# A change to a kernel

A Trainium2 kernel in Tile for eight cores. Each change is traced through the code before it is run; then its result is given, and at the end why.

## The inputs

From the reference program:

~~~python
kernel_name = 'mk_seq_preln_d2_jaxref_r8_9f8cfd'
~~~

The reference program's inputs, by name, type and shape, before any split over the cores:

~~~text
L0_attn_x: bfloat16 [4, 512, 256]
L0_attn_q_kernel: bfloat16 [16, 256, 128]
L0_attn_kv_kernel: bfloat16 [2, 8, 256, 128]
L0_attn_out_kernel: bfloat16 [16, 128, 256]
L0_attn_q_norm_scale: bfloat16 [128]
L0_attn_k_norm_scale: bfloat16 [128]
L0_ffn_gate_w: bfloat16 [16, 256]
L0_ffn_w1: bfloat16 [16, 352, 256]
L0_ffn_w2: bfloat16 [16, 256, 176]
L0_ffn_shared_w1: bfloat16 [704, 256]
L0_ffn_shared_w2: bfloat16 [256, 352]
L1_attn_Wq: bfloat16 [256, 256]
L1_attn_Wk: bfloat16 [256, 256]
L1_attn_Wv: bfloat16 [256, 256]
L1_attn_Wo: bfloat16 [256, 256]
L1_attn_bo: bfloat16 [256]
L1_ffn_w1: bfloat16 [1024, 256]
L1_ffn_b1: bfloat16 [1024]
L1_ffn_w2: bfloat16 [256, 1024]
L1_ffn_b2: bfloat16 [256]
~~~

## The kernel

This version passes the check below. Parts that the changes do not touch are left out, as marked.

~~~python
import math
import ml_dtypes
import numpy as np
from concourse import bass, mybir
from concourse.libnrt import get_dma_mask_from_physical, logical_to_physical_core_id
BF, F16, F32, I32 = mybir.dt.bfloat16, mybir.dt.float16, mybir.dt.float32, mybir.dt.int32
ACT = mybir.ActivationFunctionType
ALU = mybir.AluOpType
AX = mybir.AxisListType
POOL = mybir.EngineType.Pool
ALL = [list(range(8))]
CORES = ("core_a", "core_b", "hbm")
ATTN_SCALE = 0.08838834764831845
SET_EXP, SET_LN_EXP, SET_GELU, SET_SILU = 0, 6, 10, 18
SUM_LO, SUM_HI = 1e-30, 1e30
# ... lines 16 to 57 left out
def kernel(tc, ins, outs):
    nc = tc.nc
    ins = {k: v[:] for k, v in ins.items()}
    V, S, G, P, SY = nc.vector, nc.scalar, nc.gpsimd, nc.tensor, nc.sync
# ... lines 62 to 68 left out
    with contextlib.ExitStack() as st:
# ... lines 70 to 72 left out
        sp = st.enter_context(tc.sbuf_pool(name="small", bufs=4))
# ... lines 74 to 89 left out
        ident16, cosT, sinT = big16[:, 0:128], big16[:, 128:640], big16[:, 640:1152]
# ... lines 91 to 93 left out
        S.dma_start(out=big16[:, 0:128], in_=big16_d[:, 0:128])
# ... lines 95 to 97 left out
        SY.dma_start(out=xin[:, 0:2], in_=xdt[:, 0:2])
        SY.dma_start(out=xin[:, 2:4], in_=xdt[:, 2:4])
        SY.dma_start(out=wk[:], in_=kvd[0].rearrange("n (p k) h -> p n k h", k=2))
        SY.dma_start(out=wq[:], in_=ins["L0_attn_q_kernel"].rearrange("n (p k) h -> p n k h", k=2))
        SY.dma_start(out=big16[:, 128:1152], in_=big16_d[:, 128:1152])
        SY.dma_start(out=wv[:], in_=kvd[1].rearrange("n (p k) h -> p n k h", k=2))
        SY.dma_start(out=big[:, 0:512], in_=big_d[:, 0:512])
# ... lines 105 to 111 left out
        SY.dma_start(out=nat1[96:128, :, 2, :], in_=sw1[bass.ds(pid * 32, 32)])
# ... lines 113 to 119 left out
        SY.dma_start(out=nat2[:, :, 352:384], in_=sw2[:, :, bass.ds(pid * 32, 32)])
        f1n = T0([128, 256], BF, "f1n")
        SY.dma_start(out=f1n[:], in_=ins["L1_ffn_w1"])
        f2n = T0([128, 2, 128], BF, "f2n")
        SY.dma_start(out=f2n[:], in_=ins["L1_ffn_w2"].rearrange("(k p) f -> p k f", p=128))
        natc = T0([128, 2, 256], BF, "natc")
        SY.dma_start(out=natc[0:96], in_=sw1[256:352])
        natc2 = T0([128, 2, 96], BF, "natc2")
        SY.dma_start(out=natc2[:], in_=sw2[:, :, 256:352])
        gwn = T0([16, 256], BF, "gwn")
        SY.dma_start(out=gwn[:], in_=ins["L0_ffn_gate_w"])
        wo = T0([128, 8, 256], BF, "wo")
        SY.dma_start(out=wo[:], in_=ins["L0_attn_out_kernel"].rearrange("n h d -> h n d"))
        xown = T([128, 2, 256], BF, "xown")
        SY.dma_start(out=xown[:], in_=xd[bass.ds(half * 256, 256)].rearrange("(t p) d -> p t d", p=128))
        l1w = T([128, 4, 2, 256], BF, "l1w")
        for i, nm in enumerate(("L1_attn_Wq", "L1_attn_Wk", "L1_attn_Wv")):
            SY.dma_start(out=l1w[:, i], in_=ins[nm].rearrange("(p k) c -> p k c", k=2))
        SY.dma_start(out=l1w[:, 3], in_=ins["L1_attn_Wo"].rearrange("(k p) c -> p k c", p=128))
        SY.dma_start(out=big[:, 512:1024], in_=big_d[:, 512:1024])
        sel = T([128, 25 * 128], BF, "sel")
        brow = T([128, 1024], BF, "brow")
        ones1 = T([128, 256], BF, "ones1")
        G.memset(ones1[:], 1.0)
        onesf = T([128, 128], F32, "onesf")
# ... lines 145 to 155 left out
        SY.dma_start(out=sel[0:17, :], in_=sel_d[:, :])
        SY.dma_start(out=brow[0:1, :], in_=ins["L1_ffn_b1"].unsqueeze(0))
        bob2 = T([128, 2, 256], BF, "bob2")
        SY.dma_start(out=bob2[:, 0, :], in_=ins["L1_attn_bo"].unsqueeze(0).to_broadcast([128, 256]))
        SY.dma_start(out=bob2[:, 1, :], in_=ins["L1_ffn_b2"].unsqueeze(0).to_broadcast([128, 256]))
        va = T([128, 4, 4, 129], F16, "va")
        G.memset(va[:, :, :, 128:129], 1.0)
        every = T([128, 8, 2822], BF, "every")
# ... lines 164 to 176 left out
        thr = T([128, 2, 2], F32, "thr")
        x1 = T([128, 2, 256], F32, "x1")
        x2 = T([128, 2, 256], F32, "x2")
        xlT = T([128, 2, 256], F16, "xlT")
        xpT = T([128, 2, 256], F16, "xpT")
        with tc.psum_pool(name="ps0", bufs=1, reuse_waits="tile") as ps0, tc.sbuf_pool(name="w0", bufs=2, reuse_waits="tile") as wp:
            def pt(shape, dt, tag, bufs=1):
                return ps0.tile(shape, dt, name=tag, tag=tag, bufs=bufs)
# ... lines 185 to 196 left out
            def TB(e, i, c):
                col = (0, 1, 0, 2)[c]
                src = sinT if c >= 2 else cosT
# ... lines 200 to 204 left out
            def AR(e, n):
                for s in range(2):
                    if n < 2:
                        V.tensor_copy(wkr[:, n, s], wk[:, 2 * n : 2 * n + 2, :, 64 * s : 64 * s + 64].rearrange("p i k c -> p k i c"))
                    else:
                        n0 = 4 * ((n - 2) // 2) + n % 2
                        V.tensor_copy(wqr[:, n - 2, s], wq[:, n0 : n0 + 3 : 2, :, 64 * s : 64 * s + 64].rearrange("p i k c -> p k i c"))
            def PJ(e, n, s):
# ... lines 213 to 217 left out
            def CP(e, n, s):
                S.copy(first(("qs", n), [128, 2, 512], F16, 4)[:, s, :], tl["pj", n][:, s, :])
            def SQ(e, n, s):
# ... lines 221 to 227 left out
            def RU(e, n):
                gi, dst = rot(n)
                V.tensor_tensor(dst, tl["qs", n][:], tabs[:, gi, 0:2, :], op=ALU.mult)
            def RW(e, n):
                gi, dst = rot(n)
                for s in range(2):
                    V.tensor_tensor(first(("w", n), [128, 2, 512], F16, 4)[:, 1 - s, :], tl["qs", n][:, s, :], tabs[:, gi, 2 + s, :], op=ALU.mult)
            def RA(e, n):
                gi, dst = rot(n)
                V.tensor_tensor(dst, dst, tl["w", n][:], op=ALU.add)
            def SSK(e, n):
# ... lines 239 to 242 left out
            def RK(e, n):
# ... lines 244 to 246 left out
            def SS(e, n):
# ... lines 248 to 250 left out
            def LN(e, n):
                S.activation(tl["ss", n][:], tl["ss", n][:], ACT.Ln, bias=epst[:, 1:2])
            def EX(e, n):
                tl["r", n] = wp.tile([128, 512], F16, name="r", bufs=2)
                S.activation(tl["r", n][:], tl["ss", n][:], ACT.Exp, scale=-0.5)
            def QS(e, n):
                dst = qT[:, n - 2]
                V.tensor_tensor(dst, dst, tl["r", n][:].unsqueeze(1).to_broadcast([128, 2, 512]), op=ALU.mult)
            def VP(e, j):
# ... lines 260 to 262 left out
            def VC(e, j):
# ... lines 264 to 273 left out
            def WT(e, b):
# ... lines 275 to 277 left out
            def WC(e, b):
                n = len(blocks[8 * b : 8 * b + 8])
                S.copy(slot[:, b * 1024 : b * 1024 + n * 128], tl["wt", b][:, 0:n, :].rearrange("p a b -> p (a b)"))
            def LW(e):
# ... lines 282 to 289 left out
            def LC(e):
                tp = tl["lw"]
# ... lines 292 to 294 left out
            def WS(e, c):
# ... lines 296 to 304 left out
            def BC(e):
                with tc.collective(replica_groups=ALL, shared_outs=[every[:]], sems=1) as cc:
                    (recv,) = cc.sems
                    inc = cc.remote_dma_broadcast_einops(every[:], slot[:], remote_sem=recv, repeat="R p f -> S p R f")
                    cc.wait_inc(recv, inc, acquire=[every[:]])
            def SC(e, kp, j):
# ... lines 311 to 317 left out
            def XP(e, kp, j, i):
                nq = 256 if j < 3 else 128
                S.activation(PT[:, 2 * kp + i, j, :, 0:nq], tl["sc", kp, j][:, i, :, 0:nq], ACT.Exp, scale=rk[:, kp * 8 + j * 2 + i : kp * 8 + j * 2 + i + 1])
            def MK(e, kp, j, i):
# ... lines 322 to 324 left out
            def PV(e, kp, t, i):
# ... lines 326 to 331 left out
            def RC(e, kp, t, i):
                g = 2 * kp + i
                V.reciprocal(rca[:, t * 8 + 2 * g : t * 8 + 2 * g + 2], tl["o", t, g][:, :, 128])
            def EN(e, kp, t, i):
                g = 2 * kp + i
                rc = rca[:, t * 8 + 2 * g : t * 8 + 2 * g + 2]
                V.tensor_tensor(enc[:, t, 2 * g : 2 * g + 2, :], tl["o", t, g][:, :, 0:128], rc.unsqueeze(2).to_broadcast([128, 2, 128]), op=ALU.mult)
            def ET(e, a, t):
                tl["et", a, t] = pt([128, 4, 128], F16, "a", 4)
                for n in range(4):
                    P.transpose(tl["et", a, t][:, n, :], enc[:, t, 4 * a + n, :], ident16)
            def EC(e, a, t):
                (S.copy if e is S else V.tensor_copy)(enc[:, t, 4 * a : 4 * a + 4], tl["et", a, t][:])
            def OP(e, a, t):
# ... lines 346 to 348 left out
                else:
                    if t == 0:
                        tl["ops"] = pt([128, 4, 256], F32, "sc", 2)
# ... lines 352 to 354 left out
            def OC(e, t):
                (S.copy if e is S else V.tensor_copy)(partA[:, t, :], tl["op", t][:])
            def X0(e):
                V.tensor_tensor(x1[:], partA[:, bass.ds(vhalf * 2, 2), :], xown[:], op=ALU.add)
            def FL(e, c):
                if c == 0:
                    ok = sp.tile([128, 32], F32, name="ok")
                    V.tensor_scalar(ok[:], rca[:], SUM_HI, None, op0=ALU.is_le)
                    tl["cnt"] = sp.tile([128, 1], F32, name="cnt")
                    V.scalar_tensor_tensor(ok[:], rca[:], SUM_LO, ok[:], op0=ALU.is_ge, op1=ALU.mult)
                    V.tensor_reduce(tl["cnt"][:], ok[:], axis=AX.X, op=ALU.add)
                elif c == 1:
                    tl["fl"] = pt([1, 1], F32, "a", 4)
                    P.matmul(tl["fl"][:], lhsT=tl["cnt"][:], rhs=onesf[:, 0:1], start=True, stop=True)
                else:
                    tl["flag"] = sp.tile([1, 1], I32, name="fl")
                    V.tensor_scalar(tl["flag"][:], tl["fl"][:], 128.0 * 32 - 0.5, None, op0=ALU.is_lt)
            def SD(e):
                V.tensor_tensor(send[:], partA[:, bass.ds((1 - vhalf) * 2, 2), :], tl["ops"][:, bass.ds((1 - vhalf) * 2, 2), :], op=ALU.add)
# ... lines 374 to 402 stand in the diff
                def stats(t):
                    bs = sp.tile([128, 6], F32, name="bs")
                    V.bn_stats(bs[:], xin[:, t, :])
                    return bs
                def rsqrt(t):
                    S.activation(rs[:, t : t + 2], mv[:, t : t + 2, 1], ACT.Ln, bias=epst[:, 0:1])
                    S.activation(rs[:, t : t + 2], rs[:, t : t + 2], ACT.Exp, scale=-0.5)
                def apply(t):
                    V.tensor_scalar(xn[:, t, :], xin[:, t, :], mv[:, t, 0:1], rs[:, t : t + 1], op0=ALU.subtract, op1=ALU.mult)
                def turn(t0):
                    ps = pt([128, 2, 2, 128], F16, "a", 4)
                    for t in range(2):
                        for k in range(2):
                            P.transpose(ps[:, k, t, :], xn[:, t0 + t, k::2], ident16)
                    return ps
                vhalf = V.partition_id() % 2
                warm = pt([128, 2, 512], F32, "sc", 2)
                def keep_warm(n):
                    for i in range(n):
                        P.matmul(warm[:, 0, 0:256], lhsT=ones1[:, 0:128], rhs=ones1[:], start=True, stop=True)
                keep_warm(22)
                b = [stats(0), stats(1)]
# ... lines 425 to 427 left out
                b += [stats(2), stats(3)]
# ... lines 429 to 435 left out
                xt = xnT[:].rearrange("p k (t c) -> p k t c", c=128)
# ... lines 437 to 439 left out
                V.tensor_scalar(gqf[:, :, 2], gqf[:, :, 1], -1.0, None, op0=ALU.mult)
                keep_warm(4)
                tr2 = turn(2)
                V.tensor_copy(xt[:, :, 0:2, :], tr0[:])
                AR(V, first_pair)
                V.tensor_copy(xt[:, :, 2:4, :], tr2[:])
                keep_warm(5)
                engine = dict(S=S, V=V, G=G, P=P)
                for task in order:
                    name, eng = task.split(":")
# ... lines 450 to 454 left out
            with tc.If(flag != 0):
# ... lines 456 to 459 left out
                vf = va[:].rearrange("p j g h -> p j (g h)")
                ef = enc[:].rearrange("p t n h -> p t (n h)")
                with tc.For_i(0, 2, 1) as kp:
                    kk = xn[:].rearrange("p t d -> p (t d)").rearrange("p (s t) -> p s t", s=2)
                    V.tensor_copy(kk.rearrange("p s t -> p (s t)"), kf[:, bass.ds(kp * 1024, 1024)])
                    with tc.For_i(0, 2, 1) as h:
                        qq = xin[:].bitcast(F16).rearrange("p t d -> p (t d)").rearrange("p (s t) -> p s t", s=2)
                        V.tensor_copy(qq.rearrange("p s t -> p (s t)"), qf[:, bass.ds(kp * 2048 + h * 1024, 1024)])
                        for i in range(2):
                            b = slice(64 * i, 64 * i + 64)
                            for t in range(4):
# ... lines 471 to 473 left out
                                for c, j in enumerate(js):
                                    m0 = (t - j) * 128
                                    sc = pt([128, 128], F32, "a", 4)
# ... lines 477 to 480 left out
                                    V.tensor_tensor(ssb[:], ssb[:], negm2[:, 0, m0 : m0 + 128], op=ALU.add)
# ... lines 482 to 484 left out
                                mx = sp.tile([128, 1], F32, name="mx")
                                V.tensor_reduce(mx[:], sm[:, 0:n_, :], axis=AX.XY, op=ALU.max, negate=True)
                                pb = wp.tile([128, 2, 128], BF, name="pb", bufs=1)
                                S.activation(pb[:, 0:n_, :], sm[:, 0:n_, :], ACT.Exp, bias=mx[:])
                                o = pt([128, 129], F32, "a", 4)
                                for c, j in enumerate(js):
                                    st_ = pt([128, 128], BF, "a", 4)
                                    P.transpose(st_[:], pb[:, c, :], ident)
                                    pj = wp.tile([128, 128], BF, name="pj", bufs=1)
                                    V.tensor_copy(pj[:], st_[:])
                                    P.matmul(o[:], lhsT=pj[:], rhs=vf[:, j, bass.ds(kp * 258 + 129 * i, 129)], start=c == 0, stop=c == n_ - 1)
                                rr = sp.tile([128, 1], F32, name="rr")
                                V.reciprocal(rr[:], o[:, 128:129])
                                V.tensor_scalar(ef[:, t, bass.ds(kp * 512 + h * 128 + 256 * i, 128)], o[:, 0:128], rr[:], None, op0=ALU.mult)
                part = wq[:, 0:4].bitcast(F16).rearrange("p n k h -> p n (k h)")
                encs = wk[:].bitcast(F16).rearrange("p n k h -> p (n k) h")
                eff = enc[:].rearrange("p t n h -> p (t n h)")
                pf = part.rearrange("p t d -> p (t d)")
                with tc.For_i(0, 4, 1) as t:
                    et = pt([128, 8, 128], F16, "a", 4)
                    for n in range(8):
                        P.transpose(et[:, n, :], eff[:, bass.ds(t * 1024 + 128 * n, 128)], ident16)
# ... lines 507 to 509 left out
                        P.matmul(ops[:], lhsT=encs[:, n, :], rhs=wo[:, n, :], start=n == 0, stop=n == 7)
                    V.tensor_copy(pf[:, bass.ds(t * 256, 256)], ops[:])
                po = part.rearrange("p t d -> p (t d)")
                V.tensor_copy(send[:].rearrange("p t d -> p (t d)"), po[:, bass.ds((1 - vhalf) * 512, 512)])
                V.tensor_tensor(x1[:], part[:, bass.ds(vhalf * 2, 2), :], xown[:], op=ALU.add)
                V.memset(ops4[:], 0.0)
            V.tensor_tensor(x1[:], x1[:], ops4[:, bass.ds(vhalf * 2, 2), :], op=ALU.add)
        for i in range(2):
            G.tensor_copy(wpad[:, i, :, :, 0:16], l1w[:, i].rearrange("p k (n c) -> p k n c", c=16))
        def pair_exchange(dst, src_of, stream):
            with tc.collective(replica_groups=ALL, shared_outs=[dst[:]], sems=1, stream=stream) as cc:
                (recv,) = cc.sems
                for arm in tc.SwitchCoreId(n=128, engines=[POOL]):
                    rank = arm.logical % 8
                    to = _peer(arm, rank ^ 1)
                    cc.remote_dma(dst[:], src_of(rank), remote_sem=recv, **to)
# ... lines 526 to 531 stand in the diff
            xm = T([128, 2, 256], F16, "xm")
            xmT = T([128, 2, 256], F16, "xmT")
            comb = T([128, 2, 17], BF, "comb")
            G.memset(comb[:, :, 16:17], 1.0)
            combT = T([128, 256], BF, "combT")
            G.memset(combT[:], 0.0)
            lgs = T([128, 2, 16], F32, "lgs")
            m8 = T([128, 2, 8], F32, "m8")
            ex = T([128, 2, 16], F32, "ex")
            th = T([128, 2, 16], F32, "th")
            sm = T([128, 2], F32, "esum")
            held = {}
            def block(i):
                return 128 if i < 24 else 96
            def gate_up(i):
                r, j = divmod(i, 3)
                n = block(i)
                gu = pt([128, 2, 256], F32, "gu", 3)
                for g in range(2):
                    for k in range(2):
                        if i < 24:
                            c0 = ((j * 2 + g) * 2 + k) * 128
                            w = every[:, r, c0 : c0 + 128]
# ... lines 555 to 560 left out
            def hidden(i, gu, sg):
                n = block(i)
                held[i] = wp.tile([128, 256], BF, name="hh", bufs=7)
                V.tensor_tensor(held[i][0:n], gu[0:n, 1, :], sg[0:n], op=ALU.mult)
            def down(i):
# ... lines 566 to 570 left out
                V.tensor_tensor(ac[0:n], cb[0:n], held[i][0:n], op=ALU.mult)
                return ac
            def add_out(i, ac):
                r, j = divmod(i, 3)
                n = block(i)
                w2 = every[:, r, 1536 + 256 * j : 1792 + 256 * j] if i < 24 else w2c[0:96, :]
                for t in range(2):
                    P.matmul(y[t][:], lhsT=ac[0:n, 128 * t : 128 * t + 128], rhs=w2, start=i == 0, stop=i == 24)
            with tc.manual_schedule(engines={mybir.EngineType.PE, mybir.EngineType.Activation, mybir.EngineType.DVE}):
                warm = pt([128, 256], F32, "gu", 3)
                def keep_warm(n):
                    for i in range(n):
                        P.matmul(warm[:], lhsT=ones1[:, 0:128], rhs=ones1[:], start=True, stop=True)
# ... lines 584 to 588 left out
                for t in range(2):
                    bs = sp.tile([128, 6], F32, name="bs")
# ... lines 591 to 598 left out
                for t in range(2):
                    xt = pt([128, 2, 128], F16, f"y{t}")
# ... lines 601 to 611 left out
                V.tensor_tensor(th[:], lgs[:], m8[:, :, 0:1].to_broadcast([128, 2, 16]), op=ALU.subtract)
                first = [gate_up(0)]
                S.activation(th[:], th[:], ACT.Tanh, scale=0.5)
                first += [gate_up(1), gate_up(2)]
                V.tensor_scalar(ex[:], th[:], -1.0, 1.0, op0=ALU.mult, op1=ALU.add)
                V.reciprocal(ex[:], ex[:])
                hidden(0, *first[0])
                V.scalar_tensor_tensor(ex[:], th[:], 1.0, ex[:], op0=ALU.add, op1=ALU.mult)
                V.tensor_tensor(th[:], lgs[:], m8[:, :, 5:6].to_broadcast([128, 2, 16]), op=ALU.is_ge)
                V.tensor_reduce(sm[:], ex[:], axis=AX.X, op=ALU.add)
                hidden(1, *first[1])
                V.reciprocal(sm[:], sm[:])
                G.tensor_tensor(ex[:], ex[:], th[:], op=ALU.mult)
                G.tensor_tensor(comb[:, :, 0:16], ex[:], sm[:].unsqueeze(2).to_broadcast([128, 2, 16]), op=ALU.mult)
# ... lines 626 to 631 left out
                S.copy(combT[0:17, :], ct[:].rearrange("p t c -> p (t c)"))
                hidden(4, *gu4)
                y = [pt([128, 256], F32, f"y{t}") for t in range(2)]
                fsum = sp.tile([128, 2], F32, name="fsum")
                V.tensor_reduce(fsum[:], every[:, :, 2816:2822].rearrange("p r (c i) -> p i r c", i=2), axis=AX.XY, op=ALU.add)
                done = 0
                queue = []
                for i in range(5, 25):
                    gu = gate_up(i)
                    n = 1 if i < 9 or i - done < 3 else 2
                    queue.append((done, down(done)))
                    done += 1
                    hidden(i, *gu)
                    if n == 2:
                        queue.append((done, down(done)))
                        done += 1
                    while len(queue) > 1:
                        add_out(*queue.pop(0))
                    if i == 8:
                        fs = pt([128, 2], F32, "misc")
                        P.matmul(fs[:], lhsT=onesf[:], rhs=fsum[:], start=True, stop=True)
# ... lines 653 to 658 stand in the diff
                    add_out(*queue.pop(0))
# ... lines 660 to 686 stand in the diff
            xf = T2([128, 2, 256], F16, "xf")
# ... lines 688 to 703 stand in the diff
                S.activation(r, r, ACT.Exp, scale=-0.5)
# ... lines 705 to 724 stand in the diff
                    for k in range(2):
                        P.matmul(ps[:, t, :], lhsT=src[:, k, 128 * t : 128 * t + 128], rhs=l1w[:, 2, k, :], start=k == 0, stop=k == 1)
                V.tensor_copy(v1a[:, 2 * s : 2 * s + 2, :, 0:16], ps[:].rearrange("p t (n c) -> p t n c", c=16))
# ... lines 728 to 734 stand in the diff
                        jt = 2 * c + jj
                        P.matmul(sc[:, a, jj, :], lhsT=k1T[b0 : b0 + 32, hg, 128 * jt : 128 * jt + 128], rhs=q1T[b0 : b0 + 32, hg, :], start=True, stop=True)
# ... lines 737 to 776 stand in the diff
                        for k in range(2):
# ... lines 778 to 806 stand in the diff
                    norm_turn(t, xl[:, t, :], xlT[:, :, 128 * t : 128 * t + 128], (V.tensor_copy, S.copy)[t])
# ... lines 808 to 862 stand in the diff
                            V.tensor_reduce(mx[:], sf, axis=AX.X, op=ALU.max)
# ... lines 864 to 881 stand in the diff
                ffn_up(1)
                ffn_down(0)
                ffn_down(1)
        od = outs[0].rearrange("b t d -> (b t) d").rearrange("(r t p) d -> t p r d", p=128, t=2)
        for t in range(2):
            with tc.collective(replica_groups=ALL, shared_outs=[gath[:, t]], sems=1, stream=f"out{t}") as cc:
                (recv,) = cc.sems
                for arm in tc.SwitchCoreId(n=128, engines=[POOL]):
                    rank = arm.logical % 8
                    if rank:
                        cc.remote_dma(gath[:, t, rank], outb[:, t], remote_sem=recv, **_peer(arm, 0))
                    else:
                        cc.wait_entry_barrier(synchronizes=[])
                        me = logical_to_physical_core_id(arm.logical)
                        total = 0
# ... lines 897 to 899 left out
                        cc.wait_inc(recv, total, acquire=[gath[:, t]])
            S.dma_start(out=od[t, :, 0], in_=outb[:, t])
            SY.dma_start(out=od[t, :, 1:8], in_=gath[:, t, 1:8])
~~~

## The check

Each version is built for the chip and then run in the instruction-level simulator with its race detector on. The run must end, and the outputs must be finite and agree with the reference within bounds. A version can fail by a data race, a semaphore race, a deadlock, NaN or inf, wrong values, a read of memory that it has not written, or a refusal by the build. The simulator fills memory that was never written with NaN and refuses most reads of bytes that still belong to an earlier tile. Tile gives a tile its slot at its first write; tiles of one tag take their slots in the order in which the code first writes them, while other ready work may be reordered; a deadlock over slots is found when the kernel is built. The race detector takes semaphore waits and drains, with what follows from them, as order. Queue order serves between TensorE's matmuls and transposes, except in the row-tile case below; on another engine it does not order a compute instruction's write after an earlier compute instruction's read, whatever the distance. It also counts as data races, when nothing orders them, two engines on one PSUM bank and 32-partition quadrant, reads included; two matmuls from different row tiles of one tiling mode into one bank and quadrant; and two Pool instructions in which different Q7 cores both read or both write the same 16 partitions, the cores being counted from each operand's start partition. A wait on an engine's compute instruction covers its earlier compute instructions. Most reads of SBUF or PSUM bytes last written under another tensor's name are refused, padding included.

## Change 1, to the kernel above

~~~diff
--- before.py
+++ after.py
@@ -374,29 +374,29 @@
             fns = dict(TB=TB, AR=AR, PJ=PJ, CP=CP, SQ=SQ, RU=RU, RW=RW, RA=RA, SSK=SSK, RK=RK, SS=SS, LN=LN, EX=EX, QS=QS, VP=VP, VC=VC, WT=WT)
             fns.update(WC=WC, LW=LW, LC=LC, WS=WS, BC=BC, SC=SC, XP=XP, MK=MK, PV=PV, RC=RC, EN=EN, ET=ET, EC=EC, OP=OP, OC=OC, X0=X0, FL=FL, SD=SD)
             order = """
-                AR,4:V TB,1,1:S TB,1,2:S PJ,4,0:P AR,5:V AR,3:V TB,0,3:G TB,1,0:V CP,4,0:S SQ,4,0:G PJ,5,0:P
-                CP,5,0:S SQ,5,0:G AR,2:V AR,1:V TB,0,0:V TB,0,1:V TB,0,2:V PJ,4,1:P CP,4,1:S RW,4:V RU,4:V
-                RA,4:V VP,0:P VC,0:S SQ,4,1:G WS,0:V PJ,5,1:P CP,5,1:S RU,5:V SQ,5,1:G PJ,3,0:P CP,3,0:S
-                WS,1:G PJ,3,1:P CP,3,1:S RU,3:V SQ,3,0:G RW,3:V RA,3:V WT,0:P WC,0:S PJ,1,0:P CP,1,0:S
-                PJ,1,1:P CP,1,1:S RU,1:V SQ,1,1:G AR,0:V WT,1:P WC,1:S TB,1,3:V RW,1:V WT,2:P WC,2:S BC:G
-                PJ,2,0:P PJ,2,1:P CP,2,0:S CP,2,1:S RW,2:V SQ,2,1:G SS,5:P LN,5:S RU,2:V SQ,1,0:S RW,5:V
-                RA,5:V PJ,0,0:P PJ,0,1:P CP,0,1:S RA,1:V EX,5:S SS,4:P LN,4:S EX,4:S SSK,1:P VP,1:P VC,1:S
-                SQ,2,0:G SS,2:P LN,2:S EX,2:S QS,4:V SQ,3,1:G SS,3:P LN,3:S EX,3:S RA,2:V QS,5:V SC,1,3:P
-                QS,3:V CP,0,0:S RW,0:V SC,1,0:P SQ,0,0:G RU,0:V RA,0:V RK,1:S XP,1,3,1:S XP,1,3,0:S XP,1,0,1:S
-                MK,1,3,0:G XP,1,0,0:S MK,1,3,1:G SC,1,2:P XP,1,2,1:S MK,1,0,1:V SC,1,1:P XP,1,2,0:S MK,1,0,0:V
-                PV,1,0,0:P RC,1,0,0:V XP,1,1,0:S XP,1,1,1:S EN,1,0,0:V VP,2:P VP,3:P VC,3:S PV,1,0,1:P
-                SQ,0,1:G SSK,0:P QS,2:V SC,0,1:P SC,0,0:P MK,1,2,0:V MK,1,1,1:G MK,1,1,0:V MK,1,2,1:G
-                RC,1,0,1:V EN,1,0,1:V VC,2:S PV,1,3,0:P RC,1,3,0:V EN,1,3,0:V ET,1,0:P EC,1,0:V PV,1,1,1:P
-                RC,1,1,1:V EN,1,1,1:V RK,0:S XP,0,1,0:S XP,0,0,1:S PV,1,2,0:P PV,1,2,1:P MK,0,0,1:V RC,1,2,0:V
-                PV,1,1,0:P RC,1,2,1:V EN,1,2,1:V MK,0,1,0:G PV,0,0,1:P RC,0,0,1:V EN,0,0,1:V XP,0,0,0:S
-                MK,0,0,0:G XP,0,1,1:S SC,0,3:P XP,0,3,0:S MK,0,3,0:G SC,0,2:P XP,0,2,0:S MK,0,2,0:G XP,0,2,1:S
-                MK,0,2,1:G RC,1,1,0:V EN,1,1,0:V EN,1,2,0:V PV,0,0,0:P PV,0,1,0:P ET,1,1:P EC,1,1:S ET,1,2:P
-                EC,1,2:S RC,0,0,0:V EN,0,0,0:V ET,0,0:P RC,0,1,0:V EN,0,1,0:V PV,1,3,1:P RC,1,3,1:V PV,0,2,0:P
-                RC,0,2,0:V EN,0,2,0:V PV,0,3,0:P XP,0,3,1:S MK,0,3,1:G MK,0,1,1:V OP,1,0:P OP,1,1:P EN,1,3,1:V
-                RC,0,3,0:V EN,0,3,0:V EC,0,0:S PV,0,1,1:P PV,0,3,1:P RC,0,1,1:V PV,0,2,1:P OP,0,0:P EN,0,1,1:V
-                ET,0,1:P EC,0,1:S RC,0,3,1:V EN,0,3,1:V ET,0,3:P RC,0,2,1:V EN,0,2,1:V ET,0,2:P FL,0:V
-                EC,0,2:V EC,0,3:V OC,0:S FL,1:P FL,2:V OP,0,1:P OC,1:V ET,1,3:P EC,1,3:S OP,0,3:P OC,3:S
-                OP,0,2:P OC,2:S X0:V LW:P LC:V OP,1,2:P OP,1,3:P SD:V
+                AR,4:V AR,5:V TB,0,2:V TB,0,0:G AR,2:V TB,1,0:S PJ,4,0:P TB,1,1:S TB,1,2:V CP,4,0:S SQ,4,0:G
+                PJ,5,0:P CP,5,0:S PJ,4,1:P CP,4,1:S SQ,4,1:G TB,0,3:V SQ,5,0:G PJ,5,1:P CP,5,1:S VP,0:P VC,0:S
+                AR,1:V AR,0:V AR,3:V PJ,3,0:P PJ,3,1:P CP,3,0:S SQ,3,0:G CP,3,1:S RW,4:V WT,2:P WC,2:S WT,0:P
+                WC,0:S WT,1:P WC,1:S WS,0:V WS,1:G BC:G RW,3:V SQ,5,1:G SS,4:P LN,4:S RW,5:V PJ,2,0:P PJ,2,1:P
+                CP,2,1:S SQ,2,1:G CP,2,0:S SQ,2,0:G TB,0,1:V RU,5:V RU,3:V RU,4:V RA,4:V RU,2:V TB,1,3:V
+                EX,4:S QS,4:V PJ,1,0:P CP,1,0:S PJ,1,1:P CP,1,1:S RW,1:V RU,1:V RA,1:V SS,5:P LN,5:S PJ,0,0:P
+                PJ,0,1:P SQ,1,1:S CP,0,0:S EX,5:S SQ,1,0:G VP,1:P SS,2:P LN,2:S SSK,1:P RK,1:S SQ,3,1:G SS,3:P
+                RA,5:V QS,5:V SC,1,3:P VC,1:S CP,0,1:S RW,0:V SC,1,0:P RU,0:V RA,0:V SQ,0,1:G LN,3:S EX,3:S
+                SQ,0,0:G RW,2:V RA,2:V XP,1,3,0:S MK,1,3,0:V RA,3:V QS,3:V XP,1,3,1:S MK,1,3,1:G XP,1,0,1:S
+                VP,2:P VC,2:S XP,1,0,0:S SC,1,2:P XP,1,2,1:S SC,1,1:P EX,2:S QS,2:V VP,3:P MK,1,0,1:G
+                PV,1,0,1:P RC,1,0,1:V EN,1,0,1:V SSK,0:P MK,1,0,0:G PV,1,0,0:P RC,1,0,0:V EN,1,0,0:V
+                XP,1,2,0:S MK,1,2,0:G SC,0,1:P XP,1,1,0:S MK,1,1,0:V XP,1,1,1:S SC,0,0:P MK,1,1,1:V MK,1,2,1:G
+                VC,3:S PV,1,3,0:P ET,1,0:P RC,1,3,0:V EN,1,3,0:V EC,1,0:V RK,0:S XP,0,0,1:S MK,0,0,1:V
+                XP,0,1,0:S MK,0,1,0:G XP,0,1,1:S PV,1,1,1:P XP,0,0,0:S RC,1,1,1:V EN,1,1,1:V PV,1,1,0:P
+                RC,1,1,0:V PV,1,2,1:P MK,0,0,0:G PV,1,2,0:P SC,0,2:P XP,0,2,1:S XP,0,2,0:S MK,0,2,0:G
+                PV,0,0,1:P OP,1,0:P RC,1,2,0:V EN,1,2,0:V EN,1,1,0:V ET,1,1:P EC,1,1:S RC,1,2,1:V EN,1,2,1:V
+                ET,1,2:P EC,1,2:S PV,0,0,0:P SC,0,3:P XP,0,3,0:S RC,0,0,1:V EN,0,0,1:V PV,0,1,0:P MK,0,1,1:V
+                PV,0,1,1:P RC,0,0,0:V EN,0,0,0:V ET,0,0:P RC,0,1,0:V EN,0,1,0:V MK,0,3,0:G RC,0,1,1:V
+                EN,0,1,1:V PV,1,3,1:P RC,1,3,1:V OP,1,1:P XP,0,3,1:S MK,0,3,1:V EN,1,3,1:V PV,0,3,0:P
+                PV,0,2,0:P RC,0,3,0:V EN,0,3,0:V RC,0,2,0:V EN,0,2,0:V MK,0,2,1:G EC,0,0:S OP,0,0:P OC,0:S
+                PV,0,2,1:P RC,0,2,1:V PV,0,3,1:P ET,0,1:P OP,1,2:P RC,0,3,1:V EN,0,3,1:V ET,0,3:P EC,0,1:S
+                EN,0,2,1:V ET,0,2:P FL,0:V OP,0,1:P FL,1:P EC,0,2:V OC,1:V FL,2:V EC,0,3:S OP,0,3:P OP,0,2:P
+                OC,3:S OC,2:V X0:V ET,1,3:P EC,1,3:S LW:P LC:V OP,1,3:P SD:V
             """.split()
             first_pair = int(next(w for w in order if w.startswith("PJ"))[3])
             with tc.manual_schedule(engines={mybir.EngineType.PE, mybir.EngineType.Activation, mybir.EngineType.DVE}):
@@ -526,6 +526,25 @@
                     cc.wait_inc(recv, bin(to["dma_engine_mask"]).count("1"), acquire=[dst[:]])
         pair_exchange(prec, lambda rank: send[:], "x0")
         p0cm.__exit__(None, None, None)
+        p2 = st.enter_context(tc.sbuf_pool(name="l1", bufs=1, reuse_waits="tile"))
+        def T2(shape, dt, name):
+            return p2.tile(shape, dt, name=name)
+        fq = T2([128, 2, 8, 256], BF, "fq")
+        gath = T2([128, 2, 8, 256], BF, "gath")
+        G.memset(gath[:], 0.0)
+        fneg = T2([128, 2, 8, 256], BF, "fneg")
+        x3 = T2([128, 2, 256], F32, "x3")
+        x2b = T2([128, 2, 256], F32, "x2b")
+        x3b = T2([128, 2, 256], F32, "x3b")
+        v1a = T2([128, 4, 16, 32], F16, "v1a")
+        G.memset(v1a[:], 0.0)
+        G.memset(v1a[:, :, :, 16:17], 1.0)
+        ones16 = T2([128, 32], F16, "ones16")
+        G.memset(ones16[:], 1.0)
+        wop = T2([128, 4, 256], BF, "wop")
+        G.memset(wop[:], 0.0)
+        for a in range(4):
+            SY.dma_start(out=wop[32 * a : 32 * a + 16], in_=ins["L1_attn_Wo"].rearrange("(g a c) d -> a c g d", g=4, a=4)[a])
         with tc.psum_pool(name="ps1", bufs=1, reuse_waits="tile") as ps1, tc.sbuf_pool(name="w1", bufs=3, reuse_waits="tile") as wp:
             def pt(shape, dt, tag, bufs=1):
                 return ps1.tile(shape, dt, name=tag, tag=tag, bufs=bufs)
@@ -653,6 +672,11 @@
                         V.tensor_scalar(thr[:, :, 0], fs[:], 1.0 / 262144.0, 1e-8, op0=ALU.mult, op1=ALU.max)
                         V.tensor_scalar(thr[:, :, 1], thr[:, :, 0], -0.5, None, op0=ALU.mult)
                         V.tensor_scalar(thr[:, :, 0], thr[:, :, 0], 0.5, None, op0=ALU.mult)
+                        for c in range(2):
+                            G.tensor_scalar(fneg[:, c], every[:, :, 2304 + 256 * c : 2560 + 256 * c], thr[:, c, 1:2], None, op0=ALU.is_lt)
+                    if i in (12, 16):
+                        c = i // 16
+                        V.tensor_scalar(fq[:, c], every[:, :, 2304 + 256 * c : 2560 + 256 * c], thr[:, c, 0:1], None, op0=ALU.is_gt)
                 while done < 25:
                     queue.append((done, down(done)))
                     done += 1
@@ -660,27 +684,13 @@
                 while queue:
                     add_out(*queue.pop(0))
                 act_table(SET_LN_EXP)
-                for t in range(2):
-                    V.tensor_tensor(x2[:, t, :], x1[:, t, :], y[t][:], op=ALU.add)
-        p2 = st.enter_context(tc.sbuf_pool(name="l1", bufs=1, reuse_waits="tile"))
-        def T2(shape, dt, name):
-            return p2.tile(shape, dt, name=name)
-        fq = T2([128, 2, 8, 256], BF, "fq")
-        gath = T2([128, 2, 8, 256], BF, "gath")
-        G.memset(gath[:], 0.0)
-        fneg = T2([128, 2, 8, 256], BF, "fneg")
-        x3 = T2([128, 2, 256], F32, "x3")
-        x2b = T2([128, 2, 256], F32, "x2b")
-        x3b = T2([128, 2, 256], F32, "x3b")
-        v1a = T2([128, 4, 16, 17], F16, "v1a")
-        G.memset(v1a[:, :, :, 16:17], 1.0)
-        for i in range(2):
-            G.tensor_scalar(fneg[:, i], every[:, :, 2304 + 256 * i : 2560 + 256 * i], thr[:, i, 1:2], None, op0=ALU.is_lt)
+        for t in range(2):
+            G.tensor_tensor(x2b[:, t, :], x2[:, t, :], bob2[:, 0, :], op=ALU.add)
         with tc.psum_pool(name="ps2", bufs=1, reuse_waits="tile") as ps2, tc.sbuf_pool(name="w2", bufs=3, reuse_waits="tile") as wp:
             def pt(shape, dt, tag, bufs=1):
                 return ps2.tile(shape, dt, name=tag, tag=tag, bufs=bufs)
             def keep_warm(n):
-                warm = pt([128, 256], F32, "sc", 3)
+                warm = pt([128, 256], F32, "sc", 2)
                 for i in range(n):
                     P.matmul(warm[:], lhsT=ones1[:, 0:128], rhs=ones1[:], start=True, stop=True)
             xl = T2([128, 2, 256], F16, "xl")
@@ -688,16 +698,18 @@
             xfT = T2([128, 2, 256], F16, "xfT")
             q1T = T2([128, 4, 256], F16, "q1T")
             k1T = T2([128, 4, 512], F16, "k1T")
-            o1 = T2([128, 2, 16, 16], F16, "o1")
-            o1T = T2([128, 2, 2, 128], F16, "o1T")
+            oT = T2([128, 4, 256], F16, "oT")
+            rcT = T2([128, 4, 256], F32, "rcT")
+            okT = T2([128, 4, 2, 256], BF, "okT")
             hT = T2([128, 8, 256], BF, "hT")
             outb = T2([128, 2, 256], BF, "outb")
-            rc1 = T2([128, 2, 16], F32, "rc1")
             mv = T2([128, 2, 2, 2], F32, "mv2")
             rs = T2([128, 2, 2], F32, "rs2")
-            def norm_stats(c, t, src):
+            def stats(src):
                 bs = sp.tile([128, 6], F32, name="bs")
                 V.bn_stats(bs[:], src)
+                return bs
+            def aggregate(c, t, bs):
                 V.bn_aggr(mv[:, c, t, :], bs[:])
                 r = rs[:, c, t : t + 1]
                 S.activation(r, mv[:, c, t, 1:2], ACT.Ln, bias=epst[:, 0:1])
@@ -705,20 +717,21 @@
             def norm_apply(c, t, src, dst):
                 V.tensor_scalar(dst, src, mv[:, c, t, 0:1], rs[:, c, t : t + 1], op0=ALU.subtract, op1=ALU.mult)
             def norm_turn(t, src, dstT, copy):
-                xt = pt([128, 2, 128], F16, f"o{t}")
+                xt = pt([128, 2, 128], F16, "og", 2)
                 for k in range(2):
                     P.transpose(xt[:, k, :], src[:, k::2], ident16)
                 copy(dstT, xt[:])
-            npj = [0]
             def pj_bank():
-                npj[0] += 1
-                return pt([128, 2, 256], F32, f"o{npj[0] % 2}")
-            def project(i, h, src, dst, copy):
+                return pt([128, 2, 256], F32, "og", 2)
+            def project(i, h, src, dst, copy, split=False):
                 ps = pj_bank()
                 for a in range(2):
                     for k in range(2):
                         P.matmul(ps[:, a, :], lhsT=wpad[:, i, k, 8 * h + 4 * a : 8 * h + 4 * a + 4, :], rhs=src[:, k, :], start=k == 0, stop=k == 1)
-                copy(dst[:, 2 * h : 2 * h + 2, :], ps[:])
+                    if split:
+                        copy(dst[:, 2 * h + a, :], ps[:, a, :])
+                if not split:
+                    copy(dst[:, 2 * h : 2 * h + 2, :], ps[:])
             def values(s, src):
                 ps = pj_bank()
                 for t in range(2):
@@ -728,7 +741,7 @@
             pts = {}
             def probs(hp, c):
                 hg, i0 = divmod(2 * hp, 4)
-                sc = pt([128, 2, 2, 256], F32, "sc", 3)
+                sc = pt([128, 2, 2, 256], F32, "sc", 2)
                 for jj in range(2):
                     for a in range(2):
                         b0 = 32 * (i0 + a)
@@ -737,40 +750,47 @@
                 pe = wp.tile([128, 2, 2, 256], BF, name="pe", bufs=11)
                 S.activation(pe[:], sc[:], ACT.Exp, scale=0.25)
                 pts[hp, c] = pe
-            ob = [None, None]
-            def weighted(hp):
-                for a in range(2):
-                    n = 2 * hp + a
-                    for t in range(2):
-                        for jt in range(4):
-                            P.matmul(ob[t][:, n, :], lhsT=pts[hp, jt // 2][:, a, jt % 2, 128 * t : 128 * t + 128], rhs=v1a[:, jt, n, :], start=jt == 0, stop=jt == 3)
-            def normalise(n0, n1):
-                for t in range(2):
-                    V.reciprocal(rc1[:, t, n0:n1], ob[t][:, n0:n1, 16])
-                for t in range(2):
-                    V.tensor_tensor(o1[:, t, n0:n1], ob[t][:, n0:n1, 0:16], rc1[:, t, n0:n1].unsqueeze(2).to_broadcast([128, n1 - n0, 16]), op=ALU.mult)
-            def finish(flag_ops):
-                flag_ops(0)
-                for t in range(2):
-                    tp = pt([128, 2, 128], F16, f"o{t}")
-                    for k in range(2):
-                        P.transpose(tp[:, k, :], o1[:, t].rearrange("p n c -> p (n c)")[:, 128 * k : 128 * k + 128], ident16)
-                    V.tensor_copy(o1T[:, :, t, :], tp[:])
-                for t in range(2):
-                    ps = pt([128, 256], F32, f"o{t}")
-                    for k in range(2):
-                        P.matmul(ps[:], lhsT=o1T[:, k, t, :], rhs=l1w[:, 3, k, :], start=k == 0, stop=k == 1)
-                    V.tensor_tensor(x3[:, t, :], x2b[:, t, :], ps[:], op=ALU.add)
+            def open_group():
+                return pt([128, 2, 512], F32, "og", 2)
+            def weighted(og, g, hps, jts, which):
+                for w in which:
+                    for jt in jts:
+                        for hp in hps:
+                            for a in range(2):
+                                n = 2 * hp + a
+                                b = 32 * (n % 4)
+                                lhsT = ones16[:] if w else v1a[:, jt, n, :]
+                                P.matmul(og[b : b + 32, w, 0:256], lhsT=lhsT, rhs=pts[hp, jt // 2][:, a, jt % 2, :], start=jt == 0, stop=jt == 3)
+            def normalise(og, g, eng):
+                if eng is V:
+                    V.reciprocal(rcT[:, g, :], og[:, 1, 0:256])
+                else:
+                    S.activation(rcT[:, g, :], og[:, 1, 0:256], ACT.Ln)
+                    S.activation(rcT[:, g, :], rcT[:, g, :], ACT.Exp, scale=-1.0)
+                V.tensor_tensor(oT[:, g, :], og[:, 0, 0:256], rcT[:, g, :], op=ALU.mult)
+            def check_range(g):
+                G.tensor_scalar(okT[:, g, 0, :], rcT[:, g, :], SUM_LO, None, op0=ALU.is_ge)
+                G.tensor_scalar(okT[:, g, 1, :], rcT[:, g, :], SUM_HI, None, op0=ALU.is_le)
+            def out_proj(ps, gs):
+                for t in range(2):
+                    for g in gs:
+                        P.matmul(ps[:, t, 0:256], lhsT=oT[:, g, 128 * t : 128 * t + 128], rhs=wop[:, g, :], start=g == 0, stop=g == 3)
+            def finish(ps):
+                bs = []
+                for t in range(2):
+                    V.tensor_tensor(x3[:, t, :], x2b[:, t, :], ps[:, t, 0:256], op=ALU.add)
                     G.tensor_tensor(x3b[:, t, :], x3[:, t, :], bob2[:, 1, :], op=ALU.add)
-                    norm_stats(1, t, x3[:, t, :])
-                    flag_ops(1 + t)
+                    if t:
+                        aggregate(1, 0, bs[0])
+                    bs.append(stats(x3[:, t, :]))
+                aggregate(1, 1, bs[1])
                 for t in range(2):
                     norm_apply(1, t, x3[:, t, :], xf[:, t, :])
                 for t in range(2):
                     norm_turn(t, xf[:, t, :], xfT[:, :, 128 * t : 128 * t + 128], V.tensor_copy)
             def ffn_up(t):
                 tt = slice(128 * t, 128 * t + 128)
-                hp = pt([128, 8, 128], F32, "sc", 3)
+                hp = pt([128, 8, 128], F32, "sc", 2)
                 for q in range(2):
                     for r in range(4 * q, 4 * q + 4):
                         P.matmul(hp[:, r, :], lhsT=brow[:, 128 * r : 128 * r + 128], rhs=ones1[:, 0:128], start=True, stop=False)
@@ -778,29 +798,20 @@
                             P.matmul(hp[:, r, :], lhsT=fq[:, 0, r, 128 * k : 128 * k + 128], rhs=xfT[:, k, tt], start=False, stop=k == 1)
                     S.activation(hT[:, 4 * q : 4 * q + 4, tt], hp[:, 4 * q : 4 * q + 4], ACT.Gelu)
             def ffn_down(t):
-                yp = pt([128, 256], F32, f"o{t}")
+                yp = pt([128, 256], F32, "og", 2)
                 for r in range(8):
                     P.matmul(yp[:], lhsT=hT[:, r, 128 * t : 128 * t + 128], rhs=fq[:, 1, r, :], start=r == 0, stop=r == 7)
                 V.tensor_tensor(outb[:, t, :], x3b[:, t, :], yp[:], op=ALU.add)
-            fl1 = {}
-            def flag_ops(c):
-                if c == 0:
-                    rcp = rc1[:].rearrange("p t n -> p (t n)")
-                    ok = sp.tile([128, 32], F32, name="ok")
-                    V.tensor_scalar(ok[:], rcp, SUM_HI, None, op0=ALU.is_le)
-                    fl1["cnt"] = sp.tile([128, 1], F32, name="cnt")
-                    V.scalar_tensor_tensor(ok[:], rcp, SUM_LO, ok[:], op0=ALU.is_ge, op1=ALU.mult)
-                    V.tensor_reduce(fl1["cnt"][:], ok[:], axis=AX.X, op=ALU.add)
-                elif c == 1:
-                    ps = pt([1, 1], F32, "sc", 3)
-                    P.matmul(ps[:], lhsT=fl1["cnt"][:], rhs=onesf[:, 0:1], start=True, stop=True)
-                    fl1["f"] = sp.tile([1, 1], I32, name="fl")
-                    V.tensor_scalar(fl1["f"][:], ps[:], 128.0 * 32 - 0.5, None, op0=ALU.is_lt)
             ENG3 = {mybir.EngineType.PE, mybir.EngineType.Activation, mybir.EngineType.DVE}
             with tc.manual_schedule(engines=ENG3):
-                keep_warm(20)
-                for t in range(2):
-                    norm_stats(0, t, x2[:, t, :])
+                keep_warm(14)
+                bs = []
+                for t in range(2):
+                    V.tensor_tensor(x2[:, t, :], x1[:, t, :], y[t][:], op=ALU.add)
+                    if t:
+                        aggregate(0, 0, bs[0])
+                    bs.append(stats(x2[:, t, :]))
+                aggregate(0, 1, bs[1])
                 for t in range(2):
                     norm_apply(0, t, x2[:, t, :], xl[:, t, :])
                 for t in range(2):
@@ -808,55 +819,84 @@
                     keep_warm(2)
             pair_exchange(xpT, lambda rank: xlT[:], "x1")
             with tc.manual_schedule(engines=ENG3):
-                project(1, 0, xlT, k1T[:, :, 0:256], S.copy)
-                project(0, 0, xlT, q1T, V.tensor_copy)
-                for hp in range(3):
-                    probs(hp, 0)
+                project(1, 0, xlT, k1T[:, :, 0:256], S.copy, True)
+                project(0, 0, xlT, q1T, V.tensor_copy, True)
+                probs(0, 0)
+                probs(1, 0)
+                values(0, xlT)
+                probs(2, 0)
+                project(1, 0, xpT, k1T[:, :, 256:512], V.tensor_copy)
+                probs(3, 0)
+                values(1, xpT)
+                probs(0, 1)
                 project(0, 1, xlT, q1T, V.tensor_copy)
                 project(1, 1, xlT, k1T[:, :, 0:256], V.tensor_copy)
-                probs(3, 0)
-                values(0, xlT)
+                probs(1, 1)
+                project(1, 1, xpT, k1T[:, :, 256:512], V.tensor_copy)
+                probs(2, 1)
+                og = open_group()
+                weighted(og, 0, (0, 1), range(4), (1, 0))
+                normalise(og, 0, V)
+                check_range(0)
+                probs(3, 1)
                 probs(4, 0)
-                project(1, 0, xpT, k1T[:, :, 256:512], V.tensor_copy)
+                V.tensor_tensor(fq[:, 0], fq[:, 0], fneg[:, 0], op=ALU.subtract)
+                og = open_group()
+                weighted(og, 1, (2, 3), range(4), (1, 0))
+                normalise(og, 1, V)
+                check_range(1)
                 probs(5, 0)
-                project(1, 1, xpT, k1T[:, :, 256:512], V.tensor_copy)
-                values(1, xpT)
+                keep_warm(3)
+                probs(4, 1)
+                keep_warm(3)
+                probs(5, 1)
+                V.tensor_tensor(fq[:, 1], fq[:, 1], fneg[:, 1], op=ALU.subtract)
+                og = open_group()
+                weighted(og, 2, (4, 5), range(2), (1, 0))
                 probs(6, 0)
                 probs(7, 0)
-                for i in range(2):
-                    V.tensor_scalar(fq[:, i], every[:, :, 2304 + 256 * i : 2560 + 256 * i], thr[:, i, 0:1], None, op0=ALU.is_gt)
-                for i in range(2):
-                    V.tensor_tensor(fq[:, i], fq[:, i], fneg[:, i], op=ALU.subtract)
-                for t in range(2):
-                    V.tensor_tensor(x2b[:, t, :], x2[:, t, :], bob2[:, 0, :], op=ALU.add)
-                    ob[t] = pt([128, 16, 17], F32, f"o{t}")
-                for hp in range(3):
-                    probs(hp, 1)
-                for hp in range(8):
-                    if hp + 3 < 8:
-                        probs(hp + 3, 1)
-                    weighted(hp)
-                    if hp == 6:
-                        normalise(0, 14)
-                normalise(14, 16)
-                keep_warm(6)
-                finish(flag_ops)
+                weighted(og, 2, (4, 5), range(2, 4), (1, 0))
+                normalise(og, 2, V)
+                check_range(2)
+                probs(6, 1)
+                og = open_group()
+                weighted(og, 3, (6, 7), range(2), (1, 0))
+                probs(7, 1)
+                keep_warm(3)
+                ps = open_group()
+                out_proj(ps, range(3))
+                weighted(og, 3, (6,), range(2, 4), (1, 0))
+                keep_warm(3)
+                weighted(og, 3, (7,), range(2, 4), (1, 0))
+                normalise(og, 3, S)
+                check_range(3)
+                keep_warm(8)
+                out_proj(ps, (3,))
+                keep_warm(8)
+                finish(ps)
                 act_table(SET_GELU)
-                keep_warm(2)
-                flag1 = nc.values_load(fl1["f"][:], min_val=0, max_val=1)
+                fps = pt([1, 512], F32, "sc", 2)
+                for g in range(4):
+                    P.matmul(fps[:], lhsT=ones1[:, 0:1], rhs=okT[:, g].rearrange("p a t -> p (a t)"), start=g == 0, stop=g == 3)
+                fls = sp.tile([1, 2], F32, name="fls")
+                V.tensor_reduce(fls[:, 0:1], fps[:], axis=AX.X, op=ALU.add)
+                fli = sp.tile([1, 1], I32, name="fl")
+                V.tensor_scalar(fli[:], fls[:, 0:1], 256.0 * 1024 - 0.5, None, op0=ALU.is_lt)
+                flag1 = nc.values_load(fli[:], min_val=0, max_val=1)
             with tc.If(flag1 != 0):
                 act_table(SET_LN_EXP)
                 qf = q1T[:].rearrange("p g t -> p (g t)")
                 kf = k1T[:].rearrange("p g t -> p (g t)")
                 vf = v1a[:].rearrange("p j n c -> p j (n c)")
-                of = o1[:].rearrange("p t n c -> p t (n c)")
+                o1 = rcT[:].bitcast(F16).rearrange("p g t -> p (g t)").rearrange("p (t c) -> p t c", t=2)
+                V.memset(o1, 0.0)
                 with tc.For_i(0, 4, 1) as hg:
                     qk = wp.tile([128, 768], F16, name="qk", bufs=1)
                     V.tensor_copy(qk[:, 0:256], qf[:, bass.ds(hg * 256, 256)])
                     V.tensor_copy(qk[:, 256:768], kf[:, bass.ds(hg * 512, 512)])
                     for i in range(4):
                         for t in range(2):
-                            s = pt([128, 2, 2, 256], F32, "sc", 3)
+                            s = pt([128, 2, 2, 256], F32, "sc", 2)
                             sf = s[:, 0].rearrange("p a b -> p (a b)")
                             P.matmul(sf, lhsT=qk[32 * i : 32 * i + 32, 128 * t : 128 * t + 128], rhs=qk[32 * i : 32 * i + 32, 256:768], start=True, stop=True)
                             mx = sp.tile([128, 1], F32, name="mx")
@@ -864,18 +904,25 @@
                             V.tensor_scalar(mx[:], mx[:], -0.25, None, op0=ALU.mult)
                             pb = wp.tile([128, 512], BF, name="pb1", bufs=1)
                             S.activation(pb[:], sf, ACT.Exp, scale=0.25, bias=mx[:])
-                            tp = pt([128, 4, 128], BF, "o1")
+                            tp = pt([128, 4, 128], BF, "og", 2)
                             for jt in range(4):
                                 P.transpose(tp[:, jt, :], pb[:, 128 * jt : 128 * jt + 128], ident)
                             pj = wp.tile([128, 4, 128], BF, name="pj1", bufs=1)
                             V.tensor_copy(pj[:], tp[:])
-                            o = pt([128, 17], F32, "o0")
+                            o = pt([128, 17], F32, "og", 2)
                             for jt in range(4):
-                                P.matmul(o[:], lhsT=pj[:, jt, :], rhs=vf[:, jt, bass.ds(hg * 68 + 17 * i, 17)], start=jt == 0, stop=jt == 3)
+                                P.matmul(o[:], lhsT=pj[:, jt, :], rhs=vf[:, jt, bass.ds(hg * 128 + 32 * i, 17)], start=jt == 0, stop=jt == 3)
                             rr = sp.tile([128, 1], F32, name="rr")
                             V.reciprocal(rr[:], o[:, 16:17])
-                            V.tensor_scalar(of[:, t, bass.ds(hg * 64 + 16 * i, 16)], o[:, 0:16], rr[:], None, op0=ALU.mult)
-                finish(lambda c: None)
+                            V.tensor_scalar(o1[:, t, bass.ds(hg * 128 + 32 * i, 16)], o[:, 0:16], rr[:], None, op0=ALU.mult)
+                for t in range(2):
+                    tp = pt([128, 4, 128], F16, "og", 2)
+                    for g in range(4):
+                        P.transpose(tp[:, g, :], o1[:, t, 128 * g : 128 * g + 128], ident16)
+                    V.tensor_copy(oT[:, :, 128 * t : 128 * t + 128], tp[:])
+                ps = open_group()
+                out_proj(ps, range(4))
+                finish(ps)
                 act_table(SET_GELU)
             with tc.manual_schedule(engines=ENG3):
                 ffn_up(0)
~~~

### Trace

1. The diff in order.
   - Hunk 1 replaces the task list `order`; it touches the tags of `ps0` and which engine runs each task.
   - Hunk 2 opens pool `l1` before `ps1`. It adds `fq`, `gath`, `fneg`, `x3`, `x2b`, `x3b`, a wider `v1a`, `ones16` and `wop`.
   - Hunk 3 moves `fneg` and the `is_gt` writes of `fq` into the expert loop.
   - Hunk 4 removes the two `x2` additions after that loop, removes the old allocations, adds two Pool `x2b` additions, and cuts tag `sc` to 2.
   - Hunk 5 replaces `o1`, `o1T` and `rc1` with `oT`, `rcT` and `okT`, and splits `norm_stats`.
   - Hunks 6 to 8 add tag `og`, `weighted` by column tile, `normalise`, `check_range` and `out_proj`, and drop `flag_ops`.
   - Hunk 9 puts the `x2` additions inside the `ps2` block and rebuilds the attention order.
   - Hunk 10 adapts the fallback to `rcT`, `oT` and `og`.

2. Task list. The first `PJ` is `PJ,4,0`, so `first_pair` stays 4. The eight `TB` tasks are all present: (0,2), (0,0), (1,0), (1,1), (1,2), (0,3), (0,1), (1,3). `RU,5` follows `TB,0,1`, and `RW,4` follows `TB,0,3`. `SQ` occurs twelve times, six pairs by two halves. `BC` comes after `WS,0` and `WS,1`. `OP,1,2` follows `EC,1,2`, and `OP,1,3` follows `EC,1,3`. `SD` is last. Several task bodies are left out, so slot order inside them cannot be traced; nothing printed contradicts the list.

3. PSUM of `ps2`. Does it fit? `sc` is largest at `[128, 2, 2, 256]` F32, which is 4096 bytes or two banks, times 2 bufs: four banks. `og` is largest at `[128, 2, 512]` F32, again two banks, times 2: four banks. The total is eight of eight banks.

4. `weighted`. For n = 0, b = 0; for n = 3, b = 96; for n = 14, b = 64. The output `og[b : b + 32, w, 0:256]` lies in one quadrant and in bank w of the tile. The stationary operand is 32 columns wide with all 128 rows, so only column tiles differ. `start=jt == 0` clears flags for that bank and quadrant only, and the Trainium skill's PSUM page states that groups in different quadrants of a bank are independent. For group 2, jt 0 and 1 come first and jt 2 and 3 later, with nothing else written to that tile between them. The sums are complete.

5. `out_proj`. `ps` is opened third after groups 2 and 3, so it takes group 2's slot; `normalise(og, 2, V)` precedes it and has read both banks. For t = 0 and 1 the outputs lie in banks 0 and 1. g = 0 starts, g = 3 stops much later, with `weighted` into the other `og` slot between. No second start hits those banks.

6. Values in `oT` and `wop`. `v1a` is zero in columns 17 to 31 and one in column 16. `ones16` puts the sum on all 32 rows of a quadrant, so `rcT` is finite everywhere. `oT` row 16 of a quadrant is about 1 and rows 17 to 31 are 0. `G.memset(wop[:], 0.0)` covers those rows of `wop`, and the DMA fills rows 32a to 32a+15 with head 4g+a, which matches b = 32·(n % 4). The contraction adds nothing extra.

7. Range flag. `okT[:, g]` is 128 by 512 ones, four groups: 4·128·512 = 262144 = 256·1024. The threshold is 256·1024 − 0.5. The counts agree. `fps` uses one bank.

8. `project(..., True)` copies `ps[:, 0]` while the same bank later takes a = 1. Could the copy collide with TensorE? Tile orders two engines in one bank of a tile, so the a = 1 matmuls wait. The start for a = 1 clears flags only after a = 0 has finished both k.

9. `fneg` and `fq` in the loop. At i = 8, `thr` is written, then Pool reads `thr[:, c, 1:2]`; `fq` follows at i = 12 (c = 0) and i = 16 (c = 1). `fq` and `fneg` now exist before `ps1`. `x3b` reads `x3` after its writer. No gap appears.

10. `y` after `ps1` closes. `V.tensor_tensor(x2[:, t, :], x1[:, t, :], y[t][:], op=ALU.add)` now stands after `keep_warm(14)` in the `ps2` block. Would the warm matmuls overwrite `y`? A tile's release depends on all its accessors, so a bank would be held until V has read it, provided that a read after the pool closes is accepted. V's addition needs nothing from the warm matmuls, so no cycle arises. How the builder treats the closed pool is not shown.

11. `x2b`. Who writes `x2` before its first read? The new lines just before `ps2` are `for t in range(2):` and `G.tensor_tensor(x2b[:, t, :], x2[:, t, :], bob2[:, 0, :], op=ALU.add)`. The former writer, `V.tensor_tensor(x2[:, t, :], x1[:, t, :], y[t][:], op=ALU.add)` after `act_table(SET_LN_EXP)`, is removed. The only printed writer that remains stands in the first `manual_schedule(engines=ENG3)` of `ps2`, later in the code.

12. Could the scheduler place that write first? Dependencies follow the traced order: Pool's access of `x2` comes first as a read, V's comes second as a write. That pair is write-after-read, so V waits for Pool and never the reverse. For t = 0 and for t = 1 Pool therefore reads 256 F32 values per partition that nothing has put there. `x2` was made by `T([128, 2, 256], F32, "x2")` with no memset printed. The tile has not even been given a slot, since that comes at its first write.

13. Where that goes: `finish` adds `x2b` into `x3`, and `x3` feeds `x3b`, the norm and `outb`. A value of NaN would reach the output if the read itself were let through. The Pool operands are SBUF, so the bar on PSUM operands does not stop it sooner.

14. SBUF space. Pool `l1` now overlaps pool `w1` in time but follows the exit of `p0cm`. The sizes of `l0` and others are left out, so the total cannot be formed.

15. Weighing. Steps 3 to 9 close on printed lines. Step 10 is only possible trouble. Step 11 is certain on every schedule: `x2` is read by Pool before its only printed writer. The forecast is a refused or invalid read of never-written memory, with NaN as the alternative face of the same fault.

Verdict before the run: it reads memory that it has not written, or goes out of bounds (chance of passing: 4 in 100).

### Result

The version read memory that it had not written, or went out of bounds.

~~~text
concourse.bass_interp.WorkerFailure: Worker process crashed during simulation: 1 (exit code 1), 7 (exit code 1), 8 (exit code 1)
Worker 1 raised RuntimeError: Attempt to read data for sbuf tensor x2_192 (id: 49) accessed memory that's uninitialized
(The other workers' errors are in this exception's `raised`, and on stderr.)
~~~

## Trying a fix

Step 11 found this fault: `x2_192` in worker 1's message is the tile `x2`, read by the Pool `x2b` additions before its only writer. The repair puts that writer back before them, inside `ps1`, which also settles step 10's read of `y` after its pool closes.

~~~diff
--- before.py
+++ after.py
@@ -685,4 +685,6 @@
                     add_out(*queue.pop(0))
                 act_table(SET_LN_EXP)
+                for t in range(2):
+                    V.tensor_tensor(x2[:, t, :], x1[:, t, :], y[t][:], op=ALU.add)
         for t in range(2):
             G.tensor_tensor(x2b[:, t, :], x2[:, t, :], bob2[:, 0, :], op=ALU.add)
@@ -808,5 +810,4 @@
                 bs = []
                 for t in range(2):
-                    V.tensor_tensor(x2[:, t, :], x1[:, t, :], y[t][:], op=ALU.add)
                     if t:
                         aggregate(0, 0, bs[0])
~~~

Both halves of `x2` are written before Pool and `stats` read them, and `y` is read while `ps1` is open. The patch adds no tile, so SBUF and the eight banks of `ps2` stay as they were. The remaining risk is a fault that the early stop hid in the new attention path, whose flag count and accumulation order close on the printed lines. A pass is likely. Chance of passing: 85 in 100.

The patched version passed the check.

The run confirms that with both `x2` writes ahead of the Pool reads the check passes; it was not run on a chip. The patch cures the fault, but gives up a part of the change: the additions no longer alternate with `stats` and `aggregate` in `ps2`. "its only writer" should read the only printed writer. Step 10's read is avoided, not tested. Moving the `x2b` loop behind the V writes in `ps2` would also put the writes first in the code.

## Why change 1 failed

Tile takes dependencies from the order in which accesses are traced, so by default, and outside a loop, a read that the code puts before the write is not made to wait for it. The message shows only that the bytes read were never written; that the missing order comes from the traced order is read from the code. Before the change, both the V writes of `x2`, at the end of the expert block, and the V writer of `x2b` stood in that order. A chip would be harmed: `x2b` would be built from whatever bytes lay there and feeds `x3`, then `outb` (not run on a chip).

The trace in hindsight. The forecast before the run was right. Steps 11 and 12 decided it: the moved writer and the direction of the dependency. Step 1 misnumbers the hunks, without effect on the forecast: the diff has eleven and the step lists ten. The definition of `flag_ops` is dropped in hunk 9, the attention order is rebuilt in hunk 10, not hunk 9, and the fallback is adapted in hunks 10 and 11. Step 2 rested on left-out task bodies and step 14 on left-out sizes; the patched version keeps both the task list and the tiles and passes the check. Step 10 left open whether `y` may be read after `ps1` closes. The failing version was built with that read and reached the simulator, but the patched version reads `y` inside `ps1`, so its run does not settle the rest. Step 13's NaN path was not reached, since the read itself was refused.

To carry over. When a producer is moved into a later block, look for each consumer of its buffer and check that it still comes after the producer in the code, because Tile orders accesses as they are traced.
